# A change to a kernel

A Trainium2 kernel in raw Bass. Each change is traced through the code before it is run; then its result is given, and at the end why.

## The inputs

From the reference program:

~~~python
kernel_name = 'mk_perceiver_d1_seqx_r4_b6d09a'
~~~

The reference program's inputs, by name, type and shape:

~~~text
x: float32 [1, 128, 512]
ctx_2048: float32 [1, 12544, 512]
L0_xattn_Wq: float32 [512, 2048]
L0_xattn_Wk: float32 [512, 2048]
L0_xattn_Wv: float32 [512, 2048]
L0_xattn_Wo: float32 [2048, 512]
L0_attn_log_decay: float32 [16]
L0_attn_Wq: float32 [512, 512]
L0_attn_Wk: float32 [512, 512]
L0_attn_Wv: float32 [512, 512]
L0_attn_Wo: float32 [512, 512]
L0_attn_Wg1: float32 [512, 32]
L0_attn_Wg2: float32 [32, 512]
L0_attn_norm_w: float32 [512]
L0_ffn_w1: float32 [2048, 512]
L0_ffn_b1: float32 [2048]
L0_ffn_ln_g: float32 [2048]
L0_ffn_ln_b: float32 [2048]
L0_ffn_w2: float32 [512, 2048]
L0_ffn_b2: float32 [512]
~~~

## The kernel

This version passes the check below. Parts that the changes do not touch are left out, as marked.

~~~python
from contextlib import ExitStack
import concourse.bass as bass
from concourse import mybir
P = 128
D = 512
KC = D // P
H = 16
HD = 128
SKV = 12544
CT = 2
CW = CT * P
NCH = SKV // CW
# ... lines 13 to 16 left out
AH = 16
AHD = D // AH
WP = 16
EPS = 1e-5
NP = H // 2
WIN = 3
RING = 4
BLK = 2 * P
# ... lines 25 to 31 stand in the diff
EXP_SCALE = float(HD) ** -0.5 / (CTX_SCALE * Q_SCALE)
MAGIC = 1.5 * 2.0 ** 23
LOWEST = -3.0e38
ALU = mybir.AluOpType
ACT = mybir.ActivationFunctionType
F32 = mybir.dt.float32
F16 = mybir.dt.float16
BF16 = mybir.dt.bfloat16
AX = mybir.AxisListType
def make_steps():
    steps = []
    for r in range(-1, NCH // WIN + 1):
        for e in range(NP):
            a = r * WIN + e * WIN // NP
            lo, hi = max(a, 0), min(a + WIN, NCH)
            if lo < hi:
                steps.append((e, lo, hi - lo))
    return steps
STEPS = make_steps()
NS = len(STEPS)
def user(c, last):
    of = [k for k, (_, a, w) in enumerate(STEPS) if a <= c < a + w]
    return of[-1] if last else of[0]
def make_loads():
    order = sorted([(user(c, False), 0, c) for c in range(NCH)] + [(user(c, False) + LAG, 1, c) for c in range(NCH)])
    loads, at = [], -1
    for need, kind, c in order:
        free = user(c - RING, True) + 1 + LAG * kind if c >= RING else -1
        at = max(free, min(at + 1, need - 1)) if c >= 1 else -1
        assert at < need, (kind, c, free, at, need)
        loads.append((kind, c, at))
    return loads
LOADS = make_loads()
LOAD_OF = {(kind, c): j for j, (kind, c, _) in enumerate(LOADS)}
# ... lines 66 to 82 left out
def perceiver_layer(nc, x_d, ctx_d, qk_d, vo_d, aw_d, wg1_d, wg2_d, w12_d, ld_d, normw_d, b1_d,
                    lng_d, lnb_d, b2_d, ident_d, diff_d, mask_d, out_d):
    es = ExitStack()
    with es:
        def sb(name, cols, dt=F32):
            return es.enter_context(nc.sbuf_tensor(name, [P, cols], dt))
        def pb(name, cols):
            return es.enter_context(nc.psum_tensor(name, [P, cols], F32))
        def sem(name):
            return es.enter_context(nc.semaphore(name))
        tern_d = nc.dram_tensor("tern_d", [2 * WP, P, D], BF16, kind="Internal").ap()
        TRW = 7 * BLK * RING
        QSW = 7 * BLK
# ... lines 96 to 105 stand in the diff
        wst = sb("wst", 2 * D)
# ... lines 107 to 114 stand in the diff
        rsum = sb("rsum", 2 * H)
        alpha = sb("alpha", H)
        mx = sb("mx", 4)
        rl = sb("rl", 2)
        wabs = sb("wabs", 2 * WP)
        wsc = sb("wsc", 8)
        st = sb("st", 64)
        mhalf = sb("mhalf", AH)
        bulk16 = bulk[:, :].bitcast(F16)
        nring16 = nring[:, :].bitcast(F16)
        SL = 2 * D
        un, ut, ot = prob[:, 0:2 * D], prob[:, 2 * D:4 * D], prob[:, 4 * D:4 * D + 2 * P]
        VO = TRW + 3 * QSW
        AQ = VO + 4 * SL
        tern = bulk[:, 0:WP * D].bitcast(BF16)
        b1b, lngb = (bulk[:, WP * D + n * F:WP * D + (n + 1) * F] for n in range(2))
        ring_vo = bulk[:, VO:AQ]
        lnbb = bulk[:, AQ:AQ + F]
        aw_q = bulk[:, AQ + F:AQ + F + KC * D]
        b2b, nwb = wst[:, 0:D], wst[:, D:2 * D]
# ... lines 135 to 155 stand in the diff
        def slot(k, n=1):
            return acc[:, k * D:(k + n) * D]
        def h_rows_t(n):
            return prob[:, n * D // 2:(n + 1) * D // 2].bitcast(BF16)
        def runs(t, at, stride, n, m):
            if n == 1:
                return t[:, at:at + m]
            return t[:, at:at + n * stride].rearrange("p (n s) -> p n s", s=stride)[:, :, 0:m]
        def t_moving(k, lo, blk, c):
            start, stride, n, m, _, _ = window(k)
            return runs(bulk16, ((lo * 7 + blk) * 2 + c) * TW + start, stride, n, m)
        def q_part(e, lo, blk=0, n=1):
            at = 2 * TRW + ((e * 2 + lo) * 7 + blk) * BLK
            return bulk16[:, at:at + n * BLK]
        def n_part(c, lo, blk=0, n=1):
            at = ((ring_slot(c) * 2 + lo) * 7 + blk) * BLK
            return nring16[:, at:at + n * BLK]
# ... lines 173 to 178 left out
        val_a, val_e = ps_v[:, D - BLK:D], ps_v[:, D:D + BLK]
        val_b, val_d = ps_w[:, D - BLK:D], ps_w[:, D:D + BLK]
        def h_turned(n):
            return (ps_t, ps_s)[n // 2][:, (n % 2) * D:(n % 2) * D + D // 2].bitcast(BF16)
        def cols(k):
            return STEPS[k][2] * P
        def bank_a(k):
            return ps_s[:, D - cols(k):D]
        def bank_e(k):
            return ps_s[:, D:D + cols(k)]
        def bank_b(k):
            return ps_t[:, D - cols(k):D]
        def bank_d(k):
            return ps_t[:, D:D + cols(k)]
        def row_of(g):
            return (ps_w, ps_v)[g][:, D - BLK:D + BLK]
        def heads_of(k):
            return 2 * STEPS[k][0], 2 * STEPS[k][0] + 1
        def visit(k):
            return sum(e == STEPS[k][0] for e, _, _ in STEPS[:k])
        def alphas(k):
            return sum(visit(i) > 0 for i in range(k + 1))
        Q_ORDER = [h for k in range(NP) for h in heads_of(k)]
# ... lines 202 to 210 stand in the diff
        in_tern = sem("in_tern")
        in_aw = sem("in_aw")
        in_aw2 = [sem(f"in_aw2{n}") for n in range(3)]
        in_bc = sem("in_bc")
        half_set = sem("half_set")
        dve = sem("dve")
# ... lines 217 to 223 left out
        qk_mm = sem("qk_mm")
        q_even = sem("q_even")
        q_odd = sem("q_odd")
# ... lines 227 to 231 left out
        ctx_hi = sem("ctx_hi")
        ctx_lo = sem("ctx_lo")
# ... lines 234 to 243 left out
        d_done = sem("d_done")
# ... lines 245 to 249 left out
        hi_done = sem("hi_done")
        lo_done = sem("lo_done")
# ... lines 252 to 257 left out
        v4_done = sem("v4_done")
# ... lines 259 to 261 left out
        vd_done = sem("vd_done")
# ... lines 263 to 266 left out
        acc_done = [sem(f"acc_done{g}") for g in range(2)]
# ... lines 268 to 311 left out
        def prep_at(k):
            for j, (kind, c, at) in enumerate(LOADS):
                if at == k:
                    return j, kind, c
            return None
        def t_ring(c, lo):
            a, b = PLACES[ring_slot(c)]
            ring = bulk16[:, lo * 14 * TW:(lo + 1) * 14 * TW].rearrange("p (b w) -> p b w", w=TW)
            if b == a + 1:
# ... lines 321 to 330 stand in the diff
        def prob_part(k, blk, n=1):
            return prob[:, (blk + 1) * cols(k):(blk + 1 + n) * cols(k)]
        A21 = -1
        def prob_of(k, g):
            return prob_part(k, (A21, A11)[g], 2)
        def scores_of(k, g):
            n = cols(k)
            return (ps_s, ps_t)[g][:, D - n:D + n]
        def nmax_of(k, g, before=0):
            at = (visit(k) - before) % 2 * H + heads_of(k)[g]
            return nmax[:, at:at + 1]
        def split_exp(k):
            return window(k)[5] is not None
        def q_piece(i):
            at = 0 if i % 2 else 2 * BLK
            return q32(i // 2)[:, at:at + 2 * BLK]
        def q_blocks(ii):
            return q32(ii)[:, BLK:8 * BLK]
# ... lines 349 to 387 stand in the diff
                if n >= 2 * WP + 2:
                    sp.wait_ge(w_quant, n - 2 * WP - 1)
                elif n >= 2:
                    sp.wait_ge(w_abs, n - 1)
                sp.dma_start(wst[:, (n % 2) * D:(n % 2 + 1) * D], w12_d[n % (2 * WP)]).then_inc(in_w[n % 2], 16)
            def store_w(n):
                sp.wait_ge(w_quant, n + 1)
                sp.dma_start(tern_d[n], wter[:, (n % 2) * D:(n % 2 + 1) * D]).then_inc(out_w[n % 2], 16)
            def load_vo(f):
                if f >= 4:
                    sp.wait_ge(out_mm, f - 3)
                sp.dma_start(ring_vo[:, (f % 4) * SL:(f % 4 + 1) * SL], vo_d[Q_ORDER[f]]).then_inc(in_vo[f % 4], 16)
            for k in range(1, NS + 1):
                turn_p(k - 1, 0)
                turn_p(k - 1, 1)
                for j, (_, _, at) in enumerate(LOADS):
                    if at == k + 1:
                        load_ctx(j)
                for g in (2 * k + 6, 2 * k + 7):
                    if g < H:
                        load_qk(g)
                if k == NS - 2:
# ... lines 410 to 422 stand in the diff
                    load_w(2 * WP + (k - QUANT_AT + 1) // 2)
# ... lines 424 to 429 stand in the diff
            for n, w in enumerate((aw_k, aw_v, aw_o)):
                sp.dma_start(w, aw_d[n + 1]).then_inc(in_aw2[n], 16)
                load_vo(5 + n)
            sp.dma_start(xin, x_d).then_inc(in_xr, 16)
            load_vo(8)
            for n in range(2):
                sp.wait_ge(out_w[n], 16 * WP)
            for f in range(9, H):
                load_vo(f)
                if f in (11, 13):
                    n = (f - 11) // 2
                    sp.dma_start(tern[:, n * WP * D:(n + 1) * WP * D].rearrange("p (n d) -> p n d", d=D),
                                 tern_d[n * WP:(n + 1) * WP].rearrange("n p d -> p n d")).then_inc(in_tern, 16)
            for dst, src, n in ((nwb, normw_d, D), (b1b, b1_d, F), (lngb, lng_d, F), (lnbb, lnb_d, F), (b2b, b2_d, D)):
                sp.dma_start(dst, src.rearrange("(o n) -> o n", o=1).to_broadcast([P, n])).then_inc(in_bc, 16)
            sp.wait_ge(res, 1)
            sp.dma_start(out_d, slot(15)).then_inc(stored, 16)
            sp.wait_ge(stored, 16)
        @block.gpsimd
        def _(pool):
            nc.gpsimd.memset(mhalf[:, :], -0.5).then_inc(half_set, 1)
            pool.wait_ge(half_set, 1)
            def rsqrt_guess(n, out, var, w):
                pool.wait_ge(lnx, n)
                nc.gpsimd.tensor_tensor(out, var, mhalf[:, 0:w], ALU.pow).then_inc(lna, 1)
            rsqrt_guess(1, st[:, 9:10], st[:, 8:9], 1)
            def piece(t, n):
# ... lines 457 to 465 stand in the diff
            def sum_p(k):
                for n, (dst, a, b, op) in enumerate(((S1, A21, A22, ALU.add), (S3, A11, A21, ALU.subtract),
                                                     (S2, S1, A11, ALU.subtract), (S4, A12, S2, ALU.subtract))):
                    if n == 0:
                        pool.wait_ge(exp_done[0], k + 1)
# ... lines 471 to 478 left out
                    nc.gpsimd.tensor_tensor(prob_part(k, dst), prob_part(k, a), prob_part(k, b), op).then_inc(p_sum, 1)
            sum_t(0)
            sum_t(1)
            for k in range(NS):
# ... lines 483 to 490 left out
            rsqrt_guess(3, ms[:, 2 * AH:3 * AH], ms[:, AH:2 * AH], AH)
# ... lines 492 to 495 left out
        def _(act):
            act.wait_ge(ytp, 1)
            nc.scalar.activation(xt[:, :], ps_t[:, 0:D], ACT.Copy).then_inc(ytc, 1)
            def q_copy(ii):
                act.wait_ge(q_mm, ii + 1)
                if ii:
                    act.wait_ge(qk_mm, 2 * ii)
                nc.scalar.activation(qt[:, :], ps_c[:, BLK:2 * BLK], ACT.Copy).then_inc(q_cp, 1)
            def q_out(ii):
                act.wait_ge(qk_mm, 2 * ii + 1)
                if ii >= 2:
                    act.wait_ge(q_lo, ii)
                nc.scalar.activation(q_piece(2 * ii), ps_u[:, :], ACT.Copy, scale=Q_SCALE).then_inc(q_even, 1)
            def q_hi_part(ii):
                act.wait_ge(q_sum, 4 * (ii + 1))
                nc.scalar.activation(q_part(STEPS[ii][0], 0, 0, 7), q_blocks(ii), ACT.Copy).then_inc(q_hi, 1)
            def split_hi(k, given=None):
                found = prep_at(k) if given is None else given
                if found is None:
                    return
                j, kind, c = found
                act.wait_ge(t_sum, 4 * (j + 1))
                if kind == 0:
                    dst = t_ring(c, 0)
                    for n, d in enumerate(dst):
# ... lines 521 to 527 stand in the diff
                if k:
                    act.wait_ge(lo_done, 5 * k)
                    act.wait_ge(p_sum, 4 * k)
                total = rsum[:, 2 * h:2 * h + 1] if visit(k) else lsum[:, h:h + 1]
                if split_exp(k):
                    n, at = cols(k), window(k)[5]
# ... lines 534 to 537 left out
                    skew = HALF - at
                    nc.scalar.activation(d[:, :, 0:P].rearrange("p e (r w) -> p e r w", w=HALF),
                                         one[:, :, :, (P if at == 0 else 0):(P if at == 0 else 0) + HALF],
                                         ACT.Exp, bias=nmax_of(k, g), scale=EXP_SCALE, accum_out=rsum[:, 2 * h + 1:2 * h + 2])
                    nc.scalar.activation(d[:, :, P:n].rearrange("p e (r w) -> p e r w", w=P),
                                         one[:, :, :, at:at + P],
                                         ACT.Exp, bias=nmax_of(k, g), scale=EXP_SCALE, accum_out=total).then_inc(exp_done[g], 1)
                else:
                    nc.scalar.activation(prob_of(k, g), scores_of(k, g), ACT.Exp, bias=nmax_of(k, g), scale=EXP_SCALE,
                                         accum_out=total).then_inc(exp_done[g], 1)
            def hi_part(k, blk, n, sums):
                g = blk // PURE
# ... lines 550 to 552 left out
                if k:
                    act.wait_ge(in_pt[g], 16 * k)
                nc.scalar.activation(pp_part(k, 0, blk, n), prob_part(k, blk, n), ACT.Copy, scale=P_SCALE).then_inc(hi_done, 1)
            def value_a(k):
                act.wait_ge(v1_done, k + 1)
                if k:
                    act.wait_ge(acc_done[0], k)
# ... lines 560 to 566 stand in the diff
                    act.wait_ge(ve_done, k)
                nc.scalar.activation(part_v[:, :], val_b, ACT.Copy).then_inc(vu_copied, 1)
            def step(k):
                ii = k + 2
# ... lines 571 to 578 stand in the diff
                if ii < NP:
                    q_copy(ii)
                split_hi(k)
                if 0 <= k - ABS_AT < 2 * WP:
                    n = k - ABS_AT
                    piece = wst[:, (n % 2) * D:(n % 2 + 1) * D]
                    act.wait_ge(in_w[n % 2], 16 * (n // 2 + 1))
                    nc.scalar.activation(piece, piece, ACT.Abs, accum_out=wabs[:, n:n + 1]).then_inc(w_abs, 1)
# ... lines 587 to 597 stand in the diff
                    last.then_inc(al_done, 1)
                hi_part(k, A22, 3, 0)
                hi_part(k, S1, 1, 1)
                hi_part(k, S3, 1, 2)
                hi_part(k, S2, 1, 3)
                hi_part(k, S4, 1, 4)
                if ii < NP:
# ... lines 605 to 613 left out
            for k in range(NS):
                step(k)
            for f in range(H):
                act.wait_ge(ut_mm, f + 1)
                if f >= 2:
                    act.wait_ge(o_mm, f - 1)
# ... lines 620 to 625 stand in the diff
                    act.wait_ge(dec_p, 4)
                    nc.scalar.activation(decay[:, :], decay[:, :], ACT.Exp).then_inc(dec_e, 1)
            act.wait_ge(ytp, 2)
            nc.scalar.activation(slot(1), ps_t[:, 0:D], ACT.Copy).then_inc(ytc, 1)
            act.wait_ge(p_mm, 1)
            nc.scalar.activation(g1t[0:AHD, :], ps_a[0:AHD, 0:P], ACT.Copy).then_inc(g1_cp, 1)
# ... lines 632 to 635 left out
            nc.scalar.activation(slot(12), ps_b[:, :], ACT.Tanh, scale=0.5).then_inc(a_exp, 1)
# ... lines 637 to 640 left out
            nc.scalar.activation(slot(1), ps_t[:, 0:D], ACT.Copy).then_inc(at_cp, 1)
            act.wait_ge(ap_mm, 1)
            nc.scalar.activation(x2[:, :], ps_c[:, :], ACT.Copy).then_inc(x2_done, 1)
            act.wait_ge(f_tp, 1)
            nc.scalar.activation(prob[:, :].bitcast(BF16)[:, 0:D], ps_a[:, 0:D // 2].bitcast(BF16), ACT.Copy).then_inc(f_tc, 1)
            def h_tanh(n):
                act.wait_ge(h_done, n + 1)
                nc.scalar.activation(slot(8 + n), slot(n), ACT.Tanh, scale=0.5).then_inc(h_exp, 1)
            h_tanh(0)
            h_tanh(1)
            for n in range(4):
                act.wait_ge(h_silu, n + 1)
                nc.scalar.activation(slot(4 + n), slot(8 + n), ACT.Gelu, scale=0.5).then_inc(h_gelu, 1)
# ... lines 654 to 658 left out
            for n in range(4):
                act.wait_ge(f2_tp, n + 1)
                nc.scalar.activation(h_rows_t(n), h_turned(n),
                                     ACT.Copy).then_inc(f2_tc, 1)
        @block.vector
        def _(v):
# ... lines 665 to 680 left out
            def layer_norm(src, dst):
# ... lines 682 to 685 left out
                nc.vector.tensor_scalar(dst, src, st[:, 6:7], st[:, 9:10], ALU.subtract, ALU.mult).then_inc(ydone, 1)
# ... lines 687 to 689 left out
            def q_out(ii):
                v.wait_ge(qk_mm, 2 * ii + 2)
                if ii >= 2:
                    v.wait_ge(q_lo, ii)
                nc.vector.tensor_scalar(q_piece(2 * ii + 1), ps_a[:, :], Q_SCALE, None, ALU.mult).then_inc(q_odd, 1)
            def q_four_sums(ii):
                v.wait_ge(q_even, ii + 1)
                v.wait_ge(q_odd, ii + 1)
                a21, a22, a11, a12, s1, s2, s3, s4 = (q32(ii)[:, n * BLK:(n + 1) * BLK]
# ... lines 699 to 709 left out
            def split_lo(k, given=None):
# ... lines 711 to 713 left out
                j, kind, c = found
                v.wait_ge(ctx_hi, j + 1)
                if kind == 0:
                    hi, lo = t_ring(c, 0), t_ring(c, 1)
                    for n in range(len(hi)):
                        last = nc.vector.scalar_tensor_tensor(lo[n], t_stage(j, len(hi))[n], CTX_SCALE, hi[n], ALU.mult,
# ... lines 720 to 726 stand in the diff
                dst, a, b, done = ((bank_e(k), bank_e(k), part_u, e_done), (bank_d(k), bank_b(k), part_e, d_done))[g]
                nc.vector.tensor_tensor_reduce(dst, a, b[:, 0:cols(k)], 1.0, LOWEST, ALU.add, ALU.max,
                                               accum_out=mx[:, 2 + g:3 + g]).then_inc(done, 1)
            def max_head(k, g):
                nc.vector.reduce_max(mx[:, g:g + 1], (bank_a, bank_b)[g](k), AX.X).then_inc(mx_done, 1)
                maxima[0] += 1
            def nm_head(k, g):
                v.wait_ge(mx_done, maxima[0])
                v.wait_ge((e_done, d_done)[g], k + 1)
# ... lines 736 to 743 left out
            def lo_part(k, blk, n, place):
                v.wait_ge(hi_done, 5 * k + place)
                nc.vector.scalar_tensor_tensor(pp_part(k, 1, blk, n), prob_part(k, blk, n), P_SCALE, pp_part(k, 0, blk, n),
# ... lines 747 to 758 left out
            def add_values(k, g):
                if k < 0:
                    return
                h = heads_of(k)[g]
                v.wait_ge((v4_done, ve_done)[g], k + 1)
                if visit(k):
                    nc.vector.scalar_tensor_tensor(acc_of(h), acc_of(h), alpha[:, h:h + 1], row_of(g), ALU.mult,
                                                   ALU.add).then_inc(acc_done[g], 1)
                else:
                    nc.vector.tensor_copy(acc_of(h), row_of(g)).then_inc(acc_done[g], 1)
            def value_sum_d(k):
                v.wait_ge(v7_done, k + 1)
                v.wait_ge(ve_copied, k + 1)
                if k:
                    v.wait_ge(acc_done[0], k)
                nc.vector.tensor_tensor(val_d, val_b, part_e[:, 0:BLK], ALU.add).then_inc(vd_done, 1)
            def value_sum_e(k):
                v.wait_ge(v3_done, k + 1)
                v.wait_ge(vu_copied, k + 1)
                nc.vector.tensor_tensor(val_e, val_e, part_v[:, :], ALU.add).then_inc(ve_done, 1)
            def quant(n):
                piece = wst[:, (n % 2) * D:(n % 2 + 1) * D]
                m = n // WP
                v.wait_ge(in_w[n % 2], 16 * (WP + n // 2 + 1))
                nc.vector.tensor_scalar(piece, piece, wsc[:, 4 + m:5 + m], MAGIC, ALU.mult, ALU.add).then_inc(w_step, 1)
                v.wait_ge(w_step, 2 * n + 1)
                nc.vector.tensor_scalar(piece, piece, -MAGIC, 1.0, ALU.add, ALU.min).then_inc(w_step, 1)
# ... lines 786 to 788 left out
                nc.vector.tensor_scalar(wter[:, (n % 2) * D:(n % 2 + 1) * D], piece, -1.0, None, ALU.max).then_inc(w_quant, 1)
            def step(k):
# ... lines 791 to 804 left out
                if k + 2 < NP:
# ... lines 806 to 809 left out
                    v.wait_ge(w_abs, 2 * WP)
                    nc.vector.tensor_reduce(wsc[:, 0:2], wabs[:, :].rearrange("p (m n) -> p m n", m=2), AX.X,
                                            ALU.add).then_inc(w_sum, 1)
                if k == QUANT_AT - 1:
                    v.wait_ge(w_all, 1)
                    link(nc.vector.tensor_scalar(wsc[:, 6:8], wsc[:, 2:4], 1.0 / (F * D), 1e-5, ALU.mult, ALU.max))
# ... lines 816 to 823 stand in the diff
                lo_part(k, S2, 1, 4)
# ... lines 825 to 836 stand in the diff
            q_out(1)
            q_lo_part(0)
            q_four_sums(1)
            split_lo(-1, (1, 1, 0))
            q_lo_part(1)
            for k in range(NS):
                step(k)
            sums(NS - 1)
            v.wait_ge(lo_done, 5 * NS)
            def norm_head(f):
                h = Q_ORDER[f]
# ... lines 848 to 854 stand in the diff
                    v.wait_ge(ut_mm, f - 1)
                nc.vector.tensor_scalar(un[:, (f % 2) * D:(f % 2 + 1) * D], acc_of(h), rl[:, f % 2:f % 2 + 1],
                                        1.0 / (P_SCALE * CTX_SCALE), ALU.mult, ALU.mult).then_inc(un_done, 1)
            def o_copy(f):
                v.wait_ge(o_mm, f + 1)
                if f >= 2:
                    v.wait_ge(out_mm, f - 1)
                nc.vector.tensor_copy(ot[:, (f % 2) * P:(f % 2 + 1) * P], ps_t[:, (f % 2) * D:(f % 2) * D + P]).then_inc(o_cp, 1)
# ... lines 863 to 868 stand in the diff
            add_values(NS - 1, 0)
            norm_head(2)
            o_copy(1)
            v.wait_ge(in_const, 16 * 5)
            dec3 = decay[:, :].rearrange("p (j e t) -> p j e t", j=4, e=4)
            ld3 = ld[:, :].rearrange("p (e j o) -> p j e o", e=4, o=1)
            diff3 = diff[:, :].rearrange("p (o t) -> p o t", o=1).to_broadcast([P, 4, P])
            mask3 = mask[:, :].rearrange("p (o t) -> p o t", o=1).to_broadcast([P, 4, P])
            for f in range(2, H):
# ... lines 878 to 880 left out
                if f < 6:
                    nc.vector.tensor_tensor(dec3[:, f - 2], diff3, ld3[:, f - 2].to_broadcast([P, 4, P]), ALU.mult).then_inc(dec_p, 1)
# ... lines 883 to 890 left out
            for j in range(4):
                v.wait_ge(sc_mm, j + 1)
                src = (ps_s[:, 0:D], ps_s[:, D:2 * D], ps_t[:, 0:D], ps_t[:, D:2 * D])[j]
                nc.vector.tensor_tensor(slot(8 + j), src, decay[:, j * D:(j + 1) * D], ALU.mult).then_inc(sc_dec, 1)
# ... lines 895 to 898 left out
            link(nc.vector.tensor_reduce(ms[:, 0:AH], slot(14).rearrange("p (h e) -> p h e", h=AH), AX.X, ALU.add))
            nc.vector.tensor_scalar(ms[:, AH:2 * AH], ms[:, 0:AH], 0.25 / AHD, EPS, ALU.mult, ALU.add).then_inc(lnx, 1)
            v.wait_ge(in_bc, 16 * 5)
            nc.vector.scalar_tensor_tensor(slot(13), slot(13), 0.5, nwb, ALU.mult, ALU.mult)
            refine(ms[:, 2 * AH:3 * AH], ms[:, AH:2 * AH], ms[:, 0:AH])
            nc.vector.tensor_tensor(slot(14).rearrange("p (h e) -> p h e", h=AH),
                                    slot(13).rearrange("p (h e) -> p h e", h=AH),
                                    ms[:, 2 * AH:3 * AH].rearrange("p (h o) -> p h o", o=1).to_broadcast([P, AH, AHD]),
# ... lines 907 to 916 left out
            def to_8_bits(y, dst, ready):
                link(nc.vector.tensor_scalar(y, y, st[:, 18:19], MAGIC, ALU.mult, ALU.add))
                link(nc.vector.tensor_scalar(y, y, MAGIC + 127.0, MAGIC - 128.0, ALU.min, ALU.max))
                nc.vector.tensor_scalar(dst, y, -MAGIC, None, ALU.add).then_inc(ready, 1)
# ... lines 921 to 924 left out
            link(nc.vector.bn_stats(st[:, 0:6], x2[:, :]))
            link(nc.vector.bn_aggr(st[:, 6:8], st[:, 0:6]))
            nc.vector.tensor_scalar(st[:, 8:9], st[:, 7:8], EPS, None, ALU.add).then_inc(lnx, 1)
            link(nc.vector.tensor_scalar(y, x2[:, :], st[:, 6:7], None, ALU.subtract))
# ... lines 929 to 981 left out
            link(nc.vector.tensor_tensor(slot(14), x2[:, :], b2b, ALU.add))
# ... lines 983 to 986 left out
        def _(pe):
            mm = nc.tensor.matmul
            def transposes(dst, src, n, idn):
                for k in range(n):
                    last = nc.tensor.transpose(dst[:, k * P:(k + 1) * P], src[:, k * P:(k + 1) * P], idn[:, :])
                return last
            pe.wait_ge(ydone, 1)
            transposes(ps_t, y0, KC, ident).then_inc(ytp, 1)
            pe.wait_ge(ytc, 1)
# ... lines 996 to 1006 stand in the diff
                last.then_inc(q_mm, 1)
            def q_prime(i):
                w = qk_slot(i)
# ... lines 1010 to 1017 stand in the diff
                last.then_inc(qk_mm, 1)
            def product(k, dst, a, b, first, last):
                e = STEPS[k][0]
                _, _, n, m, _, _ = window(k)
                out = dst if n == 1 else dst.rearrange("p (n m) -> p n m", m=m)
# ... lines 1023 to 1025 left out
                                 start=(first and c == 0 and qlo == 0 and tlo == 0),
                                 stop=(last and c == 1 and qlo == 1), skip_group_check=True)
                return ins
            def value_product(k, dst, a, b, first, last):
                _, lowest, w = STEPS[k]
                g = a // PURE
# ... lines 1032 to 1038 stand in the diff
            def values(k):
                _, lowest, w = STEPS[k]
                pe.wait_ge(in_pt[0], 16 * (k + 1))
                pe.wait_ge(ctx_lo, max(LOAD_OF[(1, c)] for c in range(lowest, lowest + w)) + 1)
# ... lines 1043 to 1053 stand in the diff
                value_product(k, val_b, S2, T2, False, False).then_inc(v6_done, 1)
                value_product(k, val_a, A12, B21, False, True)
                pe.wait_ge(vu_copied, k + 1)
                value_product(k, val_b, S3, T3, False, False).then_inc(v7_done, 1)
                pe.wait_ge(ve_copied, k + 1)
                value_product(k, val_e, S4, B22, False, True).then_inc(v3_done, 1)
                pe.wait_ge(vd_done, k + 1)
                value_product(k, val_b, A22, T4, False, True).then_inc(v4_done, 1)
            def step(k):
                _, a, w = STEPS[k]
                if k < NP:
# ... lines 1065 to 1067 left out
                pe.wait_ge(ctx_lo, max(LOAD_OF[(0, c)] for c in range(a, a + w)) + 1)
# ... lines 1069 to 1074 left out
                if ii < NP:
                    q_heads(ii)
                pe.wait_ge(u_copied, k + 1)
                product(k, bank_b(k), S3, T3, False, False).then_inc(s7_done, 1)
                pe.wait_ge(e_copied, k + 1)
                product(k, bank_e(k), S4, B22, False, True).then_inc(s3_done, 1)
                if ii < NP:
                    q_prime(2 * ii)
                pe.wait_ge(d_done, k + 1)
# ... lines 1084 to 1091 stand in the diff
                q_prime(2 * ii + 1)
            for k in range(NS):
                step(k)
            def turn(f):
                pe.wait_ge(un_done, f + 1)
                pe.wait_ge(exp_done[0], NS)
# ... lines 1098 to 1100 left out
            def finish(f):
                w = ring_vo[:, (f % 4) * SL:(f % 4 + 1) * SL]
                pe.wait_ge(in_vo[f % 4], 16 * (f // 4 + 1))
                pe.wait_ge(exp_done[1], NS)
# ... lines 1105 to 1107 left out
                for c in range(KC):
                    last = mm(ps_t[:, (f % 2) * D:(f % 2) * D + HD], w[:, c * HD:(c + 1) * HD],
                              ut[:, (f % 2) * D + c * P:(f % 2) * D + (c + 1) * P], start=(c == 0), stop=(c == KC - 1))
                last.then_inc(o_mm, 1)
            def add_out(f):
                w = ring_vo[:, (f % 4) * SL:(f % 4 + 1) * SL]
                pe.wait_ge(o_cp, f + 1)
                mm(ps_u[:, :], ot[:, (f % 2) * P:(f % 2 + 1) * P], w[:, D:2 * D], start=(f == 0), stop=(f == H - 1),
                   skip_group_check=True).then_inc(out_mm, 1)
# ... lines 1117 to 1122 stand in the diff
                    turn(f + 1)
                finish(f)
                if f == 1:
                    pe.wait_ge(acc_done[1], NS)
                add_out(f - 1)
            add_out(H - 1)
# ... lines 1129 to 1133 left out
            transposes(ps_t, acc, KC, ident).then_inc(ytp, 1)
            pe.wait_ge(ytc, 2)
            yt = slot(1)
            for c in range(KC):
                last = mm(ps_a[0:AHD, 0:P], wg1[:, c * AHD:(c + 1) * AHD], yt[:, c * P:(c + 1) * P], start=(c == 0),
# ... lines 1139 to 1148 left out
            mm(ps_b[:, :], g1t[0:AHD, :], wg2[0:AHD, :], start=True, stop=True).then_inc(p_mm, 1)
# ... lines 1150 to 1155 left out
            for j in range(4):
                dst = (ps_s, ps_s, ps_t, ps_t)[j]
                for e in range(4):
                    last = mm(dst[:, (j % 2) * D + e * P:(j % 2) * D + (e + 1) * P],
                              slot(5)[AHD * j:AHD * (j + 1), e * P:(e + 1) * P],
                              slot(3)[AHD * j:AHD * (j + 1), e * P:(e + 1) * P], start=True, stop=True)
                last.then_inc(sc_mm, 1)
            pe.wait_ge(a_silu, 3)
            for j in range(4):
                pe.wait_ge(sc_dec, j + 1)
                for e in range(4):
                    h = 4 * e + j
                    last = mm(ps_u[:, h * AHD:(h + 1) * AHD], slot(8 + j)[:, e * P:(e + 1) * P],
                              slot(7)[:, h * AHD:(h + 1) * AHD], start=True, stop=True)
# ... lines 1170 to 1192 left out
            rows_t = prob[:, :].bitcast(BF16)
            for n in range(4):
                for c in range(KC):
                    dst = (ps_s, ps_s, ps_t, ps_t)[n]
                    last = mm(dst[:, (n % 2) * D:(n % 2 + 1) * D], rows_t[:, c * P:(c + 1) * P],
# ... lines 1198 to 1209 left out
def kernel(x, ctx_2048, L0_xattn_Wq, L0_xattn_Wk, L0_xattn_Wv, L0_xattn_Wo, L0_attn_log_decay, L0_attn_Wq,
# ... lines 1211 to 1222 left out
    def heads(w):
        return np.asarray(w).reshape(KC, P, H, HD).transpose(2, 1, 0, 3).reshape(H, P, KC * HD)
    wk_t = np.asarray(L0_xattn_Wk).T.reshape(H, HD, D)
    wo = np.asarray(L0_xattn_Wo).reshape(H, HD, D)
# ... lines 1227 to 1229 left out
    arrays = {
# ... lines 1231 to 1235 left out
        "wg1": rows(np.asarray(L0_attn_Wg1)),
        "wg2": np.asarray(L0_attn_Wg2),
        "w12": np.concatenate([w1, w2], axis=0),
        "ld": np.asarray(L0_attn_log_decay),
# ... lines 1240 to 1245 left out
        "diff": np.maximum(t - s, 0).astype(np.float32),
        "mask": (t >= s).astype(np.float32),
# ... lines 1248 to 1258 left out
~~~

## The check

Each version is built for the chip and then run in the instruction-level simulator with its race detector on. The run must end, and the outputs must be finite and agree with the reference within bounds. A version can fail by a data race, a semaphore race, a deadlock, NaN or inf, wrong values, a read of memory that it has not written, or a refusal by the build. The simulator fills memory that was never written with NaN and refuses most reads of bytes that still belong to an earlier tile. The race detector takes semaphore waits and drains, with what follows from them, as order. Queue order serves between TensorE's matmuls and transposes, except in the row-tile case below; on another engine it does not order a compute instruction's write after an earlier compute instruction's read, whatever the distance. It also counts as data races, when nothing orders them, two engines on one PSUM bank and 32-partition quadrant, reads included; two matmuls from different row tiles of one tiling mode into one bank and quadrant; and two Pool instructions in which different Q7 cores both read or both write the same 16 partitions, the cores being counted from each operand's start partition. A wait on an engine's compute instruction covers its earlier compute instructions. Most reads of SBUF or PSUM bytes last written under another tensor's name are refused, padding included.

## Change 1, to the kernel above

~~~diff
--- before.py
+++ after.py
@@ -25,7 +25,7 @@
 HALF = P // 2
 PLACES = ((0, 1), (2, 5), (3, 4), (6, 7))
 TW = P * RING
-LAG = 1
+LAG = 2
 CTX_SCALE = 4.0
 Q_SCALE = 16.0
 P_SCALE = 2.0 ** 14
@@ -96,10 +96,10 @@
         bulk = sb("bulk", TRW + NP * QSW)
         nring = sb("nring", TRW)
         acc = sb("acc", H * D)
-        stages = sb("stages", 2 * 8 * BLK)
+        stage = sb("stage", 8 * BLK)
         prob = sb("prob", 8 * WIN * P)
         pp = sb("pp", 2 * 7 * WIN * P, F16)
-        pt = sb("pt", 2 * 7 * WIN * P, F16)
+        pt = sb("pt", 2 * 2 * 7 * WIN * P, F16)
         part_e = sb("part_e", WIN * P)
         part_u = sb("part_u", WIN * P)
         part_v = sb("part_v", BLK)
@@ -107,8 +107,6 @@
         wter = sb("wter", 2 * D, BF16)
         ident = sb("ident", P)
         identb = sb("identb", P, BF16)
-        x2 = sb("x2", D)
-        qt = sb("qt", 2 * HD)
         ld = sb("ld", AH)
         nmax = sb("nmax", 2 * H)
         lsum = sb("lsum", H)
@@ -135,21 +133,20 @@
         aw_k, aw_v, aw_o = (nring[:, n * KC * D:(n + 1) * KC * D] for n in range(3))
         xin, x1 = (nring[:, 3 * KC * D + n * D:3 * KC * D + (n + 1) * D] for n in range(2))
         xin0, y0 = (pt[:, n * 2 * D:(n + 1) * 2 * D].bitcast(F32) for n in range(2))
-        decay = stages[:, 0:AH * P]
-        late = stages[:, 8 * BLK:16 * BLK]
+        decay = stage
+        late = pp[:, :].bitcast(F32)
         diff, mask, g1t, wg1 = (late[:, n * P:(n + 1) * P] for n in range(4))
         wg2 = late[:, 4 * P:4 * P + D]
         ms = late[:, 8 * P:8 * P + 4 * AH]
-        xt = x2
+        x2 = prob[:, 5 * D:6 * D]
+        xt, qt = acc[:, 8 * D:9 * D], acc[:, 9 * D:9 * D + 2 * HD]
         def acc_of(h):
             at = (h + 4) % H * D
             return acc[:, at:at + D]
         def qk_slot(i):
-            return (acc[:, 0:2 * D], wst[:, :], acc[:, 6 * D:8 * D], acc[:, 8 * D:10 * D])[i % 4]
+            return (acc[:, 0:2 * D], wst[:, :], acc[:, 6 * D:8 * D])[i % 3]
         def q32(ii):
             return prob[:, 0:8 * BLK] if ii == 1 else acc[:, 2 * D:6 * D]
-        def stage(j):
-            return stages[:, (j % 2) * 8 * BLK:(j % 2 + 1) * 8 * BLK]
         B11, B21, B22, T1, T2, T3, T4, B12 = range(8)
         A22, A11, A12, S1, S2, S3, S4 = range(7)
         PURE = 4
@@ -202,9 +199,9 @@
         ABS_AT, QUANT_AT = 10, 50
         in_x = sem("in_x")
         in_const = sem("in_const")
-        in_qk = [sem(f"in_qk{k}") for k in range(4)]
+        in_qk = [sem(f"in_qk{k}") for k in range(3)]
         in_vo = [sem(f"in_vo{k}") for k in range(4)]
-        in_ctx = [sem(f"in_ctx{k}") for k in range(2)]
+        in_ctx = sem("in_ctx")
         in_pt = [sem(f"in_pt{g}") for g in range(2)]
         in_w = [sem(f"in_w{k}") for k in range(2)]
         out_w = [sem(f"out_w{k}") for k in range(2)]
@@ -321,10 +318,12 @@
                 return [ring[:, :, a * HALF:(a + 2) * HALF]]
             return [ring[:, :, a * HALF:(a + 1) * HALF], ring[:, :, b * HALF:(b + 1) * HALF]]
         def t_stage(j, n):
-            blocks = stage(j)[:, 0:7 * BLK].rearrange("p (b w) -> p b w", w=P)
+            blocks = stage[:, 0:7 * BLK].rearrange("p (b w) -> p b w", w=P)
             return [blocks[:, :, i * P // n:(i + 1) * P // n] for i in range(n)]
         def p_at(k, g, lo=0, blk=0):
-            return (8 * cols(k) if g else 0) + (lo * (4, 3)[g] + blk) * cols(k)
+            return (8 * WIN * P if g else 0) + (lo * (4, 3)[g] + blk) * cols(k)
+        def pt_at(k):
+            return (k % 2) * 2 * 7 * WIN * P
         def pp_part(k, lo, blk, n=1):
             at = p_at(k, blk // PURE, lo, blk % PURE)
             return pp[:, at:at + n * cols(k)]
@@ -349,39 +348,38 @@
         @block.sync
         def _(sp):
             def load_qk(g):
-                if g >= 4:
-                    sp.wait_ge(qk_mm, g - 3)
-                sp.dma_start(qk_slot(g), qk_d[Q_ORDER[g]]).then_inc(in_qk[g % 4], 16)
+                if g >= 3:
+                    sp.wait_ge(qk_mm, g - 2)
+                sp.dma_start(qk_slot(g), qk_d[Q_ORDER[g]]).then_inc(in_qk[g % 3], 16)
             def load_ctx(j):
                 kind, c, _ = LOADS[j]
-                if j >= 2:
-                    sp.wait_ge(ctx_lo, j - 1)
+                if j:
+                    sp.wait_ge(ctx_lo, j)
                 if kind == 0:
                     for n, blk in enumerate((B11, B12, B21, B22)):
-                        sp.dma_start(stage(j)[:, blk * BLK:(blk + 1) * BLK].rearrange("p (c n) -> p c n", c=2),
-                                     ctx_d[4 * c + n // 2].rearrange("p (c h n) -> p c h n", c=2, h=2)[:, :, n % 2]).then_inc(in_ctx[j % 2], 16)
+                        sp.dma_start(stage[:, blk * BLK:(blk + 1) * BLK].rearrange("p (c n) -> p c n", c=2),
+                                     ctx_d[4 * c + n // 2].rearrange("p (c h n) -> p c h n", c=2, h=2)[:, :, n % 2]).then_inc(in_ctx, 16)
                 else:
                     for n, blk in enumerate((B11, B12, B21, B22)):
-                        sp.dma_start(stage(j)[:, blk * BLK:(blk + 1) * BLK],
-                                     ctx_d[4 * c + 2 + n // 2][:, (n % 2) * BLK:(n % 2 + 1) * BLK]).then_inc(in_ctx[j % 2], 16)
+                        sp.dma_start(stage[:, blk * BLK:(blk + 1) * BLK],
+                                     ctx_d[4 * c + 2 + n // 2][:, (n % 2) * BLK:(n % 2 + 1) * BLK]).then_inc(in_ctx, 16)
             def turn_p(k, g):
                 sp.wait_ge(lo_done, 5 * k + (2, 5)[g])
-                if k:
-                    sp.wait_ge(v4_done, k)
+                if k >= LAG:
+                    sp.wait_ge(v4_done, k - 1)
                 at, n = p_at(k, g), (8, 6)[g] * cols(k)
-                sp.dma_start_transpose(pt[:, at:at + n].rearrange("p (t q) -> p t q", q=P), pp[:, at:at + n]).then_inc(in_pt[g], 16)
+                to = pt_at(k) + at
+                sp.dma_start_transpose(pt[:, to:to + n].rearrange("p (t q) -> p t q", q=P), pp[:, at:at + n]).then_inc(in_pt[g], 16)
             sp.dma_start(xin0, x_d).then_inc(in_x, 16)
             sp.dma_start(ident[:, :], ident_d).then_inc(in_x, 16)
             load_qk(0)
             load_qk(1)
             load_ctx(0)
-            load_qk(2)
-            load_qk(3)
+            for g in range(2, 6):
+                load_qk(g)
             load_ctx(1)
-            load_qk(4)
-            load_qk(5)
+            load_qk(6)
             load_ctx(2)
-            load_qk(6)
             load_qk(7)
             load_ctx(3)
             def load_w(n):
@@ -410,13 +408,6 @@
                     sp.wait_ge(s4_done, max(i for i, step in enumerate(STEPS) if step[0] == 5) + 1)
                     for f in range(4):
                         load_vo(f)
-                if k == NS - 4:
-                    sp.wait_ge(ctx_lo, len(LOADS))
-                    sp.dma_start(diff[:, :], diff_d).then_inc(in_const, 16)
-                    sp.dma_start(mask[:, :], mask_d).then_inc(in_const, 16)
-                    sp.dma_start(ld[:, :], ld_d.rearrange("(o n) -> o n", o=1).to_broadcast([P, AH])).then_inc(in_const, 16)
-                    sp.dma_start(wg1[:, :], wg1_d).then_inc(in_const, 16)
-                    sp.dma_start(wg2[0:AHD, :], wg2_d).then_inc(in_const, 16)
                 if 0 <= k - ABS_AT + 1 < 2 * WP:
                     load_w(k - ABS_AT + 1)
                 if 0 <= k - QUANT_AT + 1 < 4 * WP and (k - QUANT_AT) % 2:
@@ -424,6 +415,12 @@
                 if 0 <= k - QUANT_AT - 1 < 4 * WP and (k - QUANT_AT) % 2:
                     store_w((k - QUANT_AT - 1) // 2)
             sp.wait_ge(s4_done, NS)
+            sp.wait_ge(in_pt[1], 16 * NS)
+            sp.dma_start(diff[:, :], diff_d).then_inc(in_const, 16)
+            sp.dma_start(mask[:, :], mask_d).then_inc(in_const, 16)
+            sp.dma_start(ld[:, :], ld_d.rearrange("(o n) -> o n", o=1).to_broadcast([P, AH])).then_inc(in_const, 16)
+            sp.dma_start(wg1[:, :], wg1_d).then_inc(in_const, 16)
+            sp.dma_start(wg2[0:AHD, :], wg2_d).then_inc(in_const, 16)
             sp.dma_start(aw_q, aw_d[0]).then_inc(in_aw, 16)
             load_vo(4)
             sp.wait_ge(v4_done, NS)
@@ -457,9 +454,9 @@
                 return t[:, n * BLK:(n + 1) * BLK]
             sums = [0]
             def sum_t(j):
-                pool.wait_ge(in_ctx[j % 2], 64 * (j // 2 + 1))
+                pool.wait_ge(in_ctx, 64 * (j + 1))
                 for dst, a, b in ((T1, B12, B11), (T2, B22, T1), (T3, B22, B12), (T4, B21, T2)):
-                    nc.gpsimd.tensor_tensor(piece(stage(j), dst), piece(stage(j), a), piece(stage(j), b),
+                    nc.gpsimd.tensor_tensor(piece(stage, dst), piece(stage, a), piece(stage, b),
                                             ALU.subtract).then_inc(t_sum, 1)
                     sums[0] += 1
                     pool.wait_ge(t_sum, sums[0])
@@ -521,7 +518,7 @@
                         last = nc.scalar.activation(d, t_stage(j, len(dst))[n], ACT.Copy, scale=CTX_SCALE)
                     last.then_inc(ctx_hi, 1)
                 else:
-                    nc.scalar.activation(n_part(c, 0, 0, 7), stage(j)[:, 0:7 * BLK], ACT.Copy, scale=CTX_SCALE).then_inc(ctx_hi, 1)
+                    nc.scalar.activation(n_part(c, 0, 0, 7), stage[:, 0:7 * BLK], ACT.Copy, scale=CTX_SCALE).then_inc(ctx_hi, 1)
             def exp_head(k, g):
                 h = heads_of(k)[g]
                 act.wait_ge(nm_done[g], k + 1)
@@ -560,7 +557,7 @@
                 nc.scalar.activation(val_b, val_a, ACT.Copy).then_inc(va_copied, 1)
             def value_e_u(k):
                 act.wait_ge(v5_done, k + 1)
-                act.wait_ge(d_done, min(k + 2, NS))
+                act.wait_ge(d_done, min(k + 1 + LAG, NS))
                 nc.scalar.activation(part_e[:, 0:BLK], val_e, ACT.Copy).then_inc(ve_copied, 1)
                 act.wait_ge(v6_done, k + 1)
                 if k:
@@ -571,8 +568,8 @@
                 act.wait_ge(s1_done, k + 1)
                 nc.scalar.activation(bank_b(k), bank_a(k), ACT.Copy).then_inc(a_copied, 1)
                 act.wait_ge(s5_done, k + 1)
-                if k >= 2:
-                    act.wait_ge(vd_done, k - 1)
+                if k > LAG:
+                    act.wait_ge(vd_done, k - LAG)
                 nc.scalar.activation(part_e[:, 0:cols(k)], bank_e(k), ACT.Copy).then_inc(e_copied, 1)
                 act.wait_ge(s6_done, k + 1)
                 nc.scalar.activation(part_u[:, 0:cols(k)], bank_b(k), ACT.Copy).then_inc(u_copied, 1)
@@ -587,11 +584,11 @@
                 if ii < NP:
                     q_out(ii)
                 exp_head(k, 0)
-                if k:
-                    value_a(k - 1)
+                if k >= LAG:
+                    value_a(k - LAG)
                 exp_head(k, 1)
-                if k:
-                    value_e_u(k - 1)
+                if k >= LAG:
+                    value_e_u(k - LAG)
                 if visit(k):
                     for g, h in enumerate(heads_of(k)):
                         last = nc.scalar.activation(alpha[:, h:h + 1], nmax_of(k, g, 1), ACT.Exp, bias=nmax_of(k, g), scale=-1.0)
@@ -620,6 +617,8 @@
                 nc.scalar.activation(ut[:, (f % 2) * D:(f % 2 + 1) * D], ps_s[:, (f % 2) * D:(f % 2 + 1) * D],
                                      ACT.Copy).then_inc(ut_cp, 1)
                 if f == 0:
+                    value_a(NS - 2)
+                    value_e_u(NS - 2)
                     value_a(NS - 1)
                     value_e_u(NS - 1)
                 if f == 6:
@@ -720,7 +719,7 @@
                                                               ALU.subtract)
                     last.then_inc(ctx_lo, 1)
                 else:
-                    nc.vector.scalar_tensor_tensor(n_part(c, 1, 0, 7), stage(j)[:, 0:7 * BLK], CTX_SCALE, n_part(c, 0, 0, 7),
+                    nc.vector.scalar_tensor_tensor(n_part(c, 1, 0, 7), stage[:, 0:7 * BLK], CTX_SCALE, n_part(c, 0, 0, 7),
                                                    ALU.mult, ALU.subtract).then_inc(ctx_lo, 1)
             maxima = [0]
             def add_and_max(k, g):
@@ -816,8 +815,8 @@
                     link(nc.vector.reciprocal(wsc[:, 4:6], wsc[:, 6:8]))
                 if 0 <= k - QUANT_AT < 4 * WP and (k - QUANT_AT) % 2 == 0:
                     quant((k - QUANT_AT) // 2)
-                if k:
-                    value_sum_d(k - 1)
+                if k >= LAG:
+                    value_sum_d(k - LAG)
                 lo_part(k, A22, 3, 1)
                 lo_part(k, S1, 1, 2)
                 lo_part(k, S3, 1, 3)
@@ -825,12 +824,12 @@
                 lo_part(k, S4, 1, 5)
                 if k + 2 < NP:
                     q_lo_part(k + 2)
-                if k == NP - 3:
+                if k == NP - 2:
                     v.wait_ge(q_lo, NP)
-                if k:
-                    value_sum_e(k - 1)
-                add_values(k - 1, 1)
-                add_values(k - 1, 0)
+                if k >= LAG:
+                    value_sum_e(k - LAG)
+                add_values(k - LAG, 1)
+                add_values(k - LAG, 0)
             q_out(0)
             q_four_sums(0)
             split_lo(-1, (0, 0, 0))
@@ -848,7 +847,7 @@
                 if f == 0:
                     v.wait_ge(l_done, 2 * alphas(NS - 1))
                 for g in range(2):
-                    v.wait_ge(acc_done[g], NS - 1 if f < 2 else NS)
+                    v.wait_ge(acc_done[g], NS - LAG if f < 2 else NS)
                 nc.vector.reciprocal(rl[:, f % 2:f % 2 + 1], lsum[:, h:h + 1]).then_inc(rl_done, 1)
                 v.wait_ge(rl_done, f + 1)
                 if f >= 2:
@@ -863,6 +862,10 @@
             norm_head(0)
             norm_head(1)
             o_copy(0)
+            value_sum_d(NS - 2)
+            value_sum_e(NS - 2)
+            add_values(NS - 2, 1)
+            add_values(NS - 2, 0)
             value_sum_d(NS - 1)
             value_sum_e(NS - 1)
             add_values(NS - 1, 1)
@@ -996,11 +999,11 @@
             for bank in (ps_t[:, 0:D], ps_b):
                 mm(bank, ident[:, :], xt[:, :], start=True, stop=True, skip_group_check=True)
             def q_heads(ii):
-                if ii >= 4:
-                    pe.wait_ge(acc_done[0], ii - 3)
+                if ii >= 5:
+                    pe.wait_ge(acc_done[0], ii - 4)
                 for i in (2 * ii, 2 * ii + 1):
                     w = qk_slot(i)
-                    pe.wait_ge(in_qk[i % 4], 16 * (i // 4 + 1))
+                    pe.wait_ge(in_qk[i % 3], 16 * (i // 3 + 1))
                     for c in range(KC):
                         last = mm(ps_c[:, BLK + (i % 2) * HD:BLK + (i % 2 + 1) * HD], w[:, c * HD:(c + 1) * HD], xt[:, c * P:(c + 1) * P],
                                   start=(c == 0), stop=(c == KC - 1), skip_group_check=True)
@@ -1010,8 +1013,8 @@
                 pe.wait_ge(q_cp, i // 2 + 1)
                 if i in (2, 3):
                     pe.wait_ge((q_even, q_odd)[i % 2], 1)
-                if i >= 8:
-                    pe.wait_ge(acc_done[1], i // 2 - 3)
+                if i >= 10:
+                    pe.wait_ge(acc_done[1], i // 2 - 4)
                 for c in range(KC):
                     last = mm((ps_u, ps_a)[i % 2][:, c * P:(c + 1) * P], w[:, D + c * P:D + (c + 1) * P],
                               qt[:, (i % 2) * HD:(i % 2 + 1) * HD], start=True, stop=True)
@@ -1032,7 +1035,7 @@
                 for n in range(w):
                     c = next(c for c in range(lowest, lowest + w) if ring_slot(c) == window(k)[4][n])
                     for plo, clo in ((0, 0), (0, 1), (1, 0)):
-                        tile = p_at(k, g, plo, a % PURE) + n * P
+                        tile = pt_at(k) + p_at(k, g, plo, a % PURE) + n * P
                         ins = mm(dst, pt[:, tile:tile + P], n_part(c, clo, b), start=(first and n == 0 and plo == 0 and clo == 0),
                                  stop=(last and n == w - 1 and plo == 1), skip_group_check=True)
                 return ins
@@ -1043,11 +1046,11 @@
                 if k:
                     pe.wait_ge(acc_done[0], k)
                     pe.wait_ge(acc_done[1], k)
-                if k + 3 < NP:
-                    pe.wait_ge(q_even, k + 4)
+                if k + 4 < NP:
+                    pe.wait_ge(q_even, k + 5)
                 value_product(k, val_a, A11, B11, True, False).then_inc(v1_done, 1)
-                if k + 3 < NP:
-                    pe.wait_ge(q_odd, k + 4)
+                if k + 4 < NP:
+                    pe.wait_ge(q_odd, k + 5)
                 value_product(k, val_e, S1, T1, True, False).then_inc(v5_done, 1)
                 pe.wait_ge(in_pt[1], 16 * (k + 1))
                 pe.wait_ge(va_copied, k + 1)
@@ -1084,8 +1087,8 @@
                 product(k, bank_b(k), A22, T4, False, True).then_inc(s4_done, 1)
                 if ii < NP:
                     q_prime(2 * ii + 1)
-                if k:
-                    values(k - 1)
+                if k >= LAG:
+                    values(k - LAG)
             for ii in range(2):
                 q_heads(ii)
                 q_prime(2 * ii)
@@ -1117,6 +1120,7 @@
             turn(0)
             turn(1)
             finish(0)
+            values(NS - 2)
             values(NS - 1)
             for f in range(1, H):
                 if f + 1 < H:
~~~

### Trace

1. The diff, in order.
   - `LAG` 1→2: load schedule and the delay of `values`.
   - `stages` (two halves) → single `stage`; `pt` doubled; `x2`, `qt` lose their own tensors.
   - `decay` = `stage`; `late` (`diff`, `mask`, `g1t`, `wg1`, `wg2`, `ms`) moves onto `pp`; `x2` onto `prob`; `xt`, `qt` onto `acc` slots 8 and 9.
   - `qk_slot` 4→3 slots, `in_qk` 3 semaphores, one `in_ctx`.
   - `p_at` gets a fixed group offset; `pt_at(k)` is new.
   - `load_qk`, `load_ctx`, `turn_p` waits; prologue load order; the constant loads move behind `in_pt[1]`.
   - Pool, Activation, Vector and PE: lagged value calls, shifted `acc_done`, `q_even`, `q_odd`, `vd_done`, `d_done` counts, and a tail that drains two steps.

2. Space and sizes. Per partition: stage −8192 bytes, pt +10752, x2 −2048, qt −1024, in all −512. `stage` has 2048 columns, which is `AH * P`. `late` has 2688 fp32 columns and uses 1088. `x2` is `prob` 2560:3072, clear of `un`, `ut`, `ot` (up to 2304) and of `q32(1)` (0:2048). `pp` ends at 8·384+6·384 = 5376, exactly its size; `pt` is 10752 and `pt_at` gives 0 or 5376.

3. Does the schedule still meet its assertion? STEPS begins e3, e4, e5 (w=1), e6, e7 (w=2), then e0.. (w=3); NS = 5+128+3 = 136. LOADS: (0,c0) −1, (1,c0) −1, (0,c1) 0, (0,c2) 1, (1,c1) 2, (1,c2) 3, (0,c3) 4, (1,c3) 5. Then (0,c4) is freed by user 7 at 8, (0,c5) at 11, (1,c4) at 12 against need 13, and (1,c5) at 13. A middle trip: (0,c8) 19, (1,c7) 20 < 21. From entry 1 on `at` rises strictly, and entry 1 is still (1, c0) as the prologue's `(1, 1, 0)` assumes.

4. Single stage. `load_ctx(j)` waits `ctx_lo >= j`, so load j−1 has been summed, split high and split low. The single `in_ctx` reaches 64(j+1) only after all four copies of load j, since load j+1 waits for its consumers. Prologue: `load_ctx(1)` needs the first split and `load_qk(5)` needs `qk_mm` 3, which is `q_prime(2)`; both precede any need for load 1. In sp trip k the load for k+1 waits for the split of an earlier step at most k, after both transposes of k−1 were issued. The line placing `sum_t` and `split_lo` inside the step is left out; nothing printed forms a cycle.

5. Query slots. `load_qk(g)` waits `qk_mm >= g-2`, the last reader of slot g%3. `load_qk(7)` waits `qk_mm` 5, `q_prime(4)` in PE step 0, which uses loads 4 and 5, already issued. Semaphores: `in_qk[i % 3]` gets its next increment only after its wait was passed.

6. `xt` and `qt` in `acc` slots 8 and 9. They belong to heads 4 and 5, pair e2, first step 7. The last reads are `q_heads(7)` and `q_prime(15)` in PE step 5; `add_values(7, 1)` and `add_values(7, 0)` run in Vector step 9 behind `ve_done` 8 and `v4_done` 8. Step 3 writes slots 0 and 1 after `ve_done` 4, which follows PE's `values(3)`, issued after `q_prime(15)`. Step 4 writes slots 2 and 3 at Vector step 6, where `k == NP - 2` waits `q_lo`. These close.

7. Lagged values. `q_heads(ii)` runs in PE step ii−2, after `values(ii-5)`, and waits `acc_done[0] >= ii-4`: matching. `q_prime` uses i//2−4: the same. `values(k)` in PE step k+2 waits `q_even >= k+5`, the last `q_out` issued before. For `part_e`, Activation step k waits `vd_done >= k-2`, covering `value_sum_d(k-3)` of the previous step; `value_e_u(k-2)` waits `d_done >= k+1`, before it overwrites. In the tail, min(NS+1, NS) is NS. Both closing `values` calls have their Activation and Vector partners in the same order.

8. Double `pt`. `turn_p(k)` waits `v4_done >= k-1`, the end of `values(k-2)`, which read the same half. An `nring` split at user+3 is preceded by `s1_done` of that step, and PE issued that product after `values(user)`. Closed.

9. `pp` between steps. The groups wait separately: `act.wait_ge(in_pt[g], 16 * k)`. Vector's low parts wait `hi_done`, thus the same group's count. With the fixed offset, group 0 stays under 3072 and group 1 above, so neither needs the other's count.

10. `pp` after the last step: do the constant loads meet a transpose still reading? For k = 135, w=1 and cols = 128. `turn_p(135, 0)` reads `pp[0:1024]` and increments `in_pt[0]`; `turn_p(135, 1)` reads `pp[3072:3840]` and increments `in_pt[1]`. sp then waits `s4_done >= NS` and `in_pt[1] >= 16 * NS`, and issues `diff`. `diff` is fp32 0:128, which is fp16 0:256 of `pp`; `mask` is fp16 256:512, `wg1` 768:1024. All three lie in what `turn_p(135, 0)` reads.

11. Is `in_pt[0] >= 16 * 136` implied? Its waiter is PE's `values(135)`, in the tail; sp learns of that only at the `out_mm` wait of `load_vo(4)`, printed after the constant loads. `s4_done` 136 comes from PE step 135, which afterwards calls `values(133)`. `turn_p(135, 1)` waits `lo_done` 680 and `v4_done` 134; Activation's waits reach only 16·135. The remaining candidate is queue order, both transposes being issued from sp. The Trainium skill's DMA page says completion is not FIFO per issuing engine and a later DMA's full count says nothing of an earlier one's other engines. The write is therefore unordered with the read. The old code put these constants in `stages` behind `ctx_lo`, where no transpose read.

12. Weighing. Slots, counts and the lagged pipeline hold. The fault is the DMA writes of `diff`, `mask` and `wg1` into `pp` with the last group-0 transpose waited for on no path; it exists on every run as a missing order. The reserve is that the detector might take same-queue DMA completions as ordered. A data race is the forecast.

Verdict before the run: it fails with a data race (chance of passing: 36 in 100).

### Result

The version passed the check. It also gave the right result on a Trainium2 chip.

## Why change 1 passed

A near version failed with a data race:

~~~text
RaceCondition: Single-core race (core 0)
WRITE(pp) without proper synchronization with prior op READ(pp) that updates in_pt1 to 48, but this WRITE only waited on in_pt1 >= 32. The prior op is SDMA packets on HWDGE queue of SP (qSPDynamicHW) engines 0,1,2,3,4,5,6,7,8,9,10,11,12,13,14,15 (#43 on engine 0).
Prior Instruction I-117 :  SP DmaTransposeAnt wait:S[v4_done]>=1 out=[dt.float16@pt_set+1024:[[10752, 128], [128, 6], [1, 128]]] in=[dt.float16@pp_set+1024:[[5376, 128], [1, 768]]] tile_src_rows=16 tile_src_cols=128  update:S[in_pt1]+=16
[cut]
~~~

From that version to this one:

~~~diff
--- before.py
+++ after.py
@@ -322,5 +322,5 @@
             return [blocks[:, :, i * P // n:(i + 1) * P // n] for i in range(n)]
         def p_at(k, g, lo=0, blk=0):
-            return (8 * cols(k) if g else 0) + (lo * (4, 3)[g] + blk) * cols(k)
+            return (8 * WIN * P if g else 0) + (lo * (4, 3)[g] + blk) * cols(k)
         def pt_at(k):
             return (k % 2) * 2 * 7 * WIN * P
~~~

The easiest place to break is `pp`, where step widths differ. Activation guards each part only with `act.wait_ge(in_pt[g], 16 * k)`, its own group. The fixed `8 * WIN * P` keeps group 0 below column 3072 and group 1 from there on, so that wait suffices.

The near version used `8 * cols(k)`. Its message names the read: columns 1024 to 1791, raising `in_pt1` to 48. That is group 1 of step 2 (one chunk, 128 columns). Step 3 has 256 columns, so its group 0 covers 0 to 2047. Its high parts end at column 1023, so the write (its line is cut off) must be Vector's `lo_part(k, A22, 3, 1)` of step 3, on columns 1024 to 1791. It waits only for `hi_done`, behind which Activation had waited for group 0's count and, in step 2, for `in_pt1 >= 32`.

The other narrow place is the constants. `sp.wait_ge(in_pt[1], 16 * NS)` is the only new wait before `diff`, `mask` and `wg1` overwrite what `turn_p(135, 0)` read. Both last transposes leave sp in order. The message lists engines 0 to 15 for a transpose of the same shape as the last group 1 one; group 0 also spans 128 partitions, so likely uses all 16. The Trainium skill's DMA page states that a later descriptor's completion on one engine's queue guarantees that earlier ones finished reading. The full count therefore likely covers both reads.

The trace in hindsight. Step 11 went wrong. It rendered the DMA page as "a later DMA's full count says nothing of an earlier one's other engines". The page says this of a later k = 1 DMA after an earlier k = 16 one. The trace never counted the engines of the two transposes.

In `turn_p`, `pp[:, at:at + n]` spans 128 partitions for both groups, and `(8, 6)[g] * cols(k)` changes only the free size. The page's divisor rule points to 16 engines for each; it does not spell out transposes, but the later message shows 16 for one. The hazard is also a write after a read, for which the same page gives the within-queue guarantee. So the missing wait on `in_pt[0]` was no missing order.

Step 12 wrongly called the fault present on every run. Step 9 did close the near version's fault correctly. The other recounted figures hold: 136 steps, the load times, −512 bytes, the `pp` columns.

To carry over. When one DMA's semaphore stands in for an earlier DMA from the same issuing queue, count the engines of both and ask whether the hazard is an earlier read or an earlier write. When two groups with separate semaphores share a buffer and sizes vary by step, check that one step's group cannot reach the other group's columns of the step before.
